# A change to a kernel

A Trainium2 kernel in raw Bass. Each change is traced through the code before it is run; then its result is given, and at the end why.

## The inputs

From the reference program:

~~~python
kernel_name = 'mk_adaln_d1_jaxref_r8_c24b73'
~~~

The reference program's inputs, by name, type and shape:

~~~text
L0_attn_x: float32 [4, 512, 256]
L0_attn_wq: float32 [256, 256]
L0_attn_wk: float32 [256, 256]
L0_attn_wv: float32 [256, 256]
L0_attn_wo: float32 [256, 256]
L0_ffn_gate_w: float32 [32, 256]
L0_ffn_gate_up_proj: float32 [32, 192, 256]
L0_ffn_down_proj: float32 [32, 256, 96]
L0_ffn_shared_gate_w: float32 [512, 256]
L0_ffn_shared_up_w: float32 [512, 256]
L0_ffn_shared_down_w: float32 [256, 512]
L0_ffn_shared_expert_gate_w: float32 [1, 256]
L0_c: float32 [4, 256]
L0_wmod: float32 [256, 1536]
~~~

## The kernel

This version passes the check below. Parts that the changes do not touch are left out, as marked.

~~~python
from contextlib import ExitStack
import concourse.bass as bass
from concourse import mybir
ALU = mybir.AluOpType
ACT = mybir.ActivationFunctionType
AXX = mybir.AxisListType.X
F32 = mybir.dt.float32
F32R = mybir.dt.float32r
I32 = mybir.dt.int32
U32 = mybir.dt.uint32
P = 128
B, S, D = 4, 512, 256
H, HD = 16, 16
KD = D // P
TJ = S // P
NT = B * TJ
G = 4
NG = H // G
E, TOPK, DM, DS = 32, 4, 96, 512
CAP = P + B * S
MT = B * S * TOPK // P + E
ROW = D + 2
SKIP = 1 << 20
NY = B * S * TOPK
EPS = 1e-5
XP = 8
YP = 4
CR = 8
WP = 6
class Steps:
    def __init__(self, eng, sem):
        self.eng, self.sem, self.n = eng, sem, 0
    def did(self, ins):
        ins.then_inc(self.sem, 1)
        self.n += 1
    def wait(self):
        self.eng.wait_ge(self.sem, self.n)
    def then(self, ins):
        self.did(ins)
        self.wait()
class Turn:
    LEAD = ("TP0", "TP1", "QK0", "QK1", "QK2", "QK3", "V0", "V1", "MAX3")
    FIRST = {"MAX0": 0, "TP0": 1, "TP1": 3, "QK0": 5, "QK1": 7, "MAX1": 8, "MOD0": 9, "MOD1": 11, "V0": (13, 15),
             "MAX2": 16, "MODT": 17, "QK2": (19, 21), "QK3": 23, "MAX3": 24, "V1": (27, 29), "NT0": 30, "NT1": 31}
    MIDDLE = {"MAX0": 0, "QK0": 1, "WO0": 3, "WO1": 5, "MAX1": 8, "QK1": 9, "V0": (11, 13), "HT0": 14, "HT1": 15,
              "MAX2": 16, "LOG": 17, "QK2": (19, 21), "QK3": 23, "MAX3": 24, "RANK": 25, "V1": (27, 29), "NT0": 30, "NT1": 31}
    LAST = {"MAX0": 0, "WO0": 3, "WO1": 5, "MAX1": 8, "HT0": 12, "HT1": 13, "LOG": 15, "MAX2": 16, "RANK": 20}
    WHEN = {"NORM": (10, 11, 12, 13), "TOP": 18, "EXPERTS": 19, "SHIFT": 20, "EXPS": 21, "ONE": 21, "CHOICE": 22, "BEFORE": 23,
            "WEIGHTS": 25, "RANKED": 26, "SLOTS": 27, "ENDED": 28}
    WHEN_LAST = {"NORM": (10, 10, 11, 11), "TOP": 16, "EXPERTS": 16, "SHIFT": 16, "EXPS": 17, "ONE": 17, "CHOICE": 17, "BEFORE": 18,
                 "WEIGHTS": 19, "RANKED": 20, "SLOTS": 20, "ENDED": 21}
    def __init__(self, b, kinds, used):
        self.b, self.kinds = b, kinds
        self.att, self.pre, self.post, self.mod, self.fill = (kind in kinds for kind in ("att", "pre", "post", "mod", "fill"))
        self.next = "next" in kinds
        self.uses, self.places = {}, {}
        if b < 0:
            for n, name in enumerate(self.LEAD):
                self.take(name, n % 2, used)
        elif self.att:
            half = 0
            for name, place in (self.FIRST if self.mod else self.LAST if self.fill else self.MIDDLE).items():
                if self.next or not name.startswith("NT"):
                    places = place if isinstance(place, tuple) else (place,)
                    self.places[name] = places
                    if self.fill and places[0] >= 16:
                        half = 1 - half
                    self.take(name, half, used)
    def at(self, name, place):
        return name in self.places and self.places[name][-1] == place
    def now(self, name, place):
        return (self.WHEN_LAST if self.fill else self.WHEN).get(name) == place
    def halves(self, name, place):
        places = self.places.get(name, ())
        if place not in places:
            return ()
        return (0, 1) if len(places) == 1 else (places.index(place),)
    def take(self, name, m, used):
        self.uses[name] = (m, used[m])
        used[m] += 1
    def use(self, name):
        return self.uses[name]
class Finish(Turn):
    CHAIN = {1: ("WO0", "WO1"), 6: ("HT0", "HT1"), 7: ("LOG",), 10: ("RANK", "CNT"), 15: ("TAB",)}
    def __init__(self, b, used):
        super().__init__(b, {"finish"}, used)
        self.post = True
        self.shared = []
        for s in range(B - 1):
            self.shared += [f"SG0@{s}", f"SG1@{s}"] + ([f"SD0@{s - 1}", f"SD1@{s - 1}"] if s else []) + [f"SU0@{s}", f"SU1@{s}"]
            for c in range(2, 4):
                self.shared += [f"SG{c}@{s}", f"SU{c}@{s}"]
        self.shared += [f"SG0@{B - 1}", f"SG1@{B - 1}"]
        chain = 0
        for n, name in enumerate(self.shared):
            self.take(name, 2 + n % 4, used)
            for own in self.CHAIN.get(n, ()):
                self.take(own, chain % 2, used)
                chain += 1
class Late(Turn):
    BANKS = (4, 5, 0, 1)
    def __init__(self, b, used):
        super().__init__(b, {"late"}, used)
        s = B - 1
        self.shared = [f"SD0@{s - 1}", f"SD1@{s - 1}", f"SU0@{s}", f"SU1@{s}", f"SG2@{s}", f"SU2@{s}", f"SG3@{s}", f"SU3@{s}", f"SD0@{s}", f"SD1@{s}"]
        for n, name in enumerate(self.shared):
            self.take(name, self.BANKS[n % 4], used)
def adaln_moe_kernel(nc, x_in, wq, wk, wv, wo, gate, up, down, sgate, sup, sdown, c_in, wmod_in, out):
    ctx = ExitStack()
    with ctx:
        def sb(name, shape, dt=F32):
            return ctx.enter_context(nc.sbuf_tensor(name, shape, dt))
        def sem(name):
            return ctx.enter_context(nc.semaphore(name))
        def overlay(*stages):
            made, ends = [], []
            for specs in stages:
                with ExitStack() as here:
                    for name, shape, dt in specs:
                        made.append(here.enter_context(nc.sbuf_tensor(name, shape, dt)))
# ... lines 121 to 123 left out
        q_rows, k_rows, probs, v_ext, h2_even, mod_rows, up_sb, down_sb, comb = overlay(
            [("q_rows", [P, 2, NG, S], F32), ("k_rows", [P, 2, NG, S], F32), ("probs", [P, 2 * G, S], F32),
             ("v_ext", [P, 2, TJ, H, 32], F32), ("h2_even", [P, TJ, ROW], F32), ("mod_rows", [B, 4, D], F32)],
            [("up_sb", [P, KD * E * 2 * DM], F32), ("down_sb", [DM, E * D], F32)],
            [("comb", [P, NT, TOPK * D], F32)])
# ... lines 129 to 174 left out
        tails = sb("tails", [P, NT, TOPK, 2])
        dest = sb("dest", [P, 2 * XP], I32)
        lg = sb("lg", [P, TJ, E + 1])
        v8 = sb("v8", [P, TJ, 8])
        i8 = sb("i8", [P, TJ, 8], U32)
        z4, s4, sgt = (sb(n, [P, TJ]) for n in ("z4", "s4", "sgt"))
        p4, e4 = sb("p4", [P, TJ, TOPK]), sb("e4", [P, TJ, TOPK])
        sg = sb("sg", [P, NT])
        before = sb("before", [P, TJ + 1, E])
        slot_f = sb("slot_f", [P, TJ * TOPK])
        slot_i = sb("slot_i", [P, TJ * TOPK], I32)
        ntile, ctile = sb("ntile", [P, E]), sb("ctile", [P, E])
        tcol = sb("tcol", [P, 6])
        tcol2 = sb("tcol2", [P, 2])
        ps = ctx.enter_context(nc.psum_tensor("ps", [P, 8, 512], F32))
        xs = nc.dram_tensor("dispatched", [E * CAP + P, ROW], F32, kind="Internal").ap()
        yk = nc.dram_tensor("results", [NY, D], F32, kind="Internal").ap()
        modd = nc.dram_tensor("modulation", [B, 4, D], F32, kind="Internal").ap()
        mod_ld, qkv_ld, w_ld, sh_ld, up_ld = (sem(n) for n in ("mod_ld", "qkv_ld", "w_ld", "sh_ld", "up_ld"))
        x_ld = [sem(f"x_ld{i}") for i in range(B)]
        pool_s, dve_s, consts = sem("pool_s"), sem("dve_s"), sem("consts")
        c_exp, c_ready, stats, rstd_s, nmr_s, modT_ps, modT_s = (
            sem(n) for n in ("c_exp", "c_ready", "stats", "rstd_s", "nmr_s", "modT_ps", "modT_s"))
        mod_rows_s, modd_s, mod_b_ld, wo_g_s, modT2_s = (sem(n) for n in ("mod_rows_s", "modd_s", "mod_b_ld", "wo_g_s", "modT2_s"))
        xn_ready = sem("xn_ready")
        misc_full = [sem(f"misc{m}_full") for m in range(6)]
        misc_free = [sem(f"misc{m}_free") for m in range(6)]
        q_clear, ones_ld = sem("q_clear"), sem("ones_ld")
        rows_ld = [sem(f"rows_ld{g}") for g in range(NG)]
        sc_full, max_done, maxrow = sem("sc_full"), sem("max_done"), sem("maxrow")
        st_full, exp_done, pv_done, o_free, oT_s = (sem(n) for n in ("st_full", "exp_done", "pv_done", "o_free", "oT_s"))
        stats2, pow_s, rstd2_s, tanh_s = sem("stats2"), sem("pow_s"), sem("rstd2_s"), sem("tanh_s")
        rows_done, ex_in, ex_out, chosen_s, slots_s = (
            sem(n) for n in ("rows_done", "ex_in", "ex_out", "chosen_s", "slots_s"))
        h2_norm, weights_s = (sem(n) for n in ("h2_norm", "weights_s"))
        disp = [sem(f"disp{j}") for j in range(TJ)]
        tcol_s, tab_s, pad_s = sem("tcol_s"), sem("tab_s"), sem("pad_s")
        xe_ld = [sem(f"xe_ld{i}") for i in range(XP)]
        t_full, t_done, u_full, esilu_s, hid_s, ht_full, ht_done, y_full, y_done = (
            sem(n) for n in ("t_full", "t_done", "u_full", "esilu_s", "hid_s", "ht_full", "ht_done", "y_full", "y_done"))
        y_out = [sem(f"y_out{i}") for i in range(YP)]
        comb_ld = [sem(f"comb_ld{i}") for i in range(NT)]
        part_s, sum_full, prod_s, x3_done, stored, late_s = (sem(n) for n in ("part_s", "sum_full", "prod_s", "x3_done", "stored", "late_s"))
        passed = sem("passed")
        SC, ST, O, MISC = (0, 1, 2), (3, 4, 7), 5, (6, 7, 0, 1, 2, 3)
        used = [0] * len(MISC)
        lead = Turn(-1, {"pre"}, used)
        turns = [Turn(0, {"att", "pre", "mod", "next"}, used)]
        for b in range(1, B):
            turns.append(Turn(b, {"att", "post", "fill"} if b == B - 1 else {"att", "pre", "post"} if b == B - 2 else
                              {"att", "pre", "post", "next"}, used))
        fin = Finish(B, used)
        turn_of = dict(zip(range(-1, B + 1), [lead, *turns, fin]))
        all_uses = list(used)
        late = Late(B + 1, used)
        PAIRS = MT // 2
        WO_G_AT = (18, 20, 22, 26)
        ONE = P // G - 1
        def apart(eng):
            eng.sem_inc(passed, 1)
        def full(eng, t, name):
            m, n = t.use(name)
            eng.wait_ge(misc_full[m], n + 1)
            return ps[:, MISC[m], :]
        def frees(ins, t, name):
            ins.then_inc(misc_free[t.use(name)[0]], 1)
        def written(eng, t, name):
            m, n = t.use(name)
            eng.wait_ge(misc_free[m], n + 1)
        def above(eng, sem_, value):
            if value > 0:
                eng.wait_ge(sem_, value)
        def shared_turn(name):
            return fin if name in fin.uses else late
        def h2_columns(s, k):
            return h2T[:, s, k, :] if s < B - 1 else h2T_late[:, k, :]
        def st_bank(b, g, n):
            if b == B - 1 and g >= 2:
                return (ST[0:2] + SC)[(16 * (g - 2) + n) % 5]
            return ST[(16 * NG * b + 16 * g + n) % 3]
        def head(g, i):
            return 2 * G * (g // 2) + 2 * i + g % 2
        block = ctx.enter_context(nc.Block())
        @block.sync
        def _(sp):
            sp.dma_start(cT[:, :].rearrange("p (k b) -> p k b", k=KD), c_in.rearrange("(k p) b -> p k b", p=P)).then_inc(mod_ld, 16)
            sp.dma_start(wmod[:, :, 0:2 * D], wmod_in[:, 0:2 * D].rearrange("(k p) n -> p k n", p=P)).then_inc(mod_ld, 16)
            for w_d, w_s in ((wq, wq_sb), (wk, wk_sb), (wv, wv_sb)):
                sp.dma_start(w_s[:, :, :], w_d.rearrange("(k p) n -> p k n", p=P)).then_inc(qkv_ld, 16)
            def place_rows(t, c, g):
                n = t.b + 1
                m, u = t.use(f"QK{c}")
                sp.wait_ge(misc_free[m], u + 1)
                above(sp, st_full, 64 * (n - 2) + 16 * g + 16 if n >= 2 else 0)
                rows = (q_rows, k_rows)[c % 2]
                for i in range(G):
                    at = 32 * i + HD * (g % 2)
                    sp.dma_start(rows[32 * i:32 * i + HD, n % 2, g, :], qk_raw[at:at + HD, c, :]).then_inc(rows_ld[g], 16)
            def max_rows(t, g):
                m, n = t.use(f"MAX{g}")
                sp.wait_ge(misc_free[m], n + 1)
                for qt in range(TJ):
                    sp.dma_start(q_rows[ONE:P:P // G, (t.b + (g + 1) // NG) % 2, (g + 1) % NG, qt * P:(qt + 1) * P],
                                 neg_max[G * qt:G * qt + G, :]).then_inc(maxrow, 16)
            def modulation_out():
                sp.wait_ge(mod_rows_s, 2)
                sp.dma_start(modd[:, :, :], mod_rows[:, :, :]).then_inc(modd_s, 16)
                sp.wait_ge(modd_s, 16)
                sp.dma_start(gate_b[:, :, :], modd[:, 0, :].partition_broadcast(P)).then_inc(mod_b_ld, 16)
                sp.dma_start(mod_b[:, :].rearrange("p (b n) -> p b n", b=B),
                             modd[:, 1:4, :].rearrange("b f d -> b (f d)").partition_broadcast(P)).then_inc(mod_b_ld, 16)
            def pad(first, last):
                for e in range(first, last):
                    sp.dma_start(xs[e * CAP:e * CAP + P, :], pad_rows[:, :]).then_inc(pad_s, 16)
            def turn(t):
                max_rows(t, 0)
                if t.pre:
                    place_rows(t, 0, 0)
                    place_rows(t, 0, 1)
                if t.mod:
                    place_rows(t, 1, 0)
                    place_rows(t, 1, 1)
                max_rows(t, 1)
                if t.mod:
                    modulation_out()
                elif t.pre:
                    place_rows(t, 1, 0)
                    place_rows(t, 1, 1)
                if t.pre:
                    pad(11 * t.b, 11 * t.b + 11)
                max_rows(t, 2)
                if t.pre:
                    for c in (2, 3):
                        for g in (2, 3):
                            place_rows(t, c, g)
                    max_rows(t, 3)
            sp.wait_ge(consts, 3)
            sp.wait_ge(q_clear, 1)
            sp.dma_start(k_rows[ONE:P:P // G, :, :, :].rearrange("p w g n -> p (w g n)"),
                         v_ext[0:G, :, :, :, :].rearrange("p w j h d -> p (w j h d)")).then_inc(ones_ld, 16)
            for g in range(NG):
                for c in range(2):
                    place_rows(lead, 2 * (g // 2) + c, g)
            sp.dma_start(wmod[:, :, 2 * D:6 * D], wmod_in[:, 2 * D:6 * D].rearrange("(k p) n -> p k n", p=P)).then_inc(w_ld, 16)
            for w_d, w_s in ((wo, wo_sb), (gate, gate_sb)):
                sp.dma_start(w_s[:, :, :], w_d.rearrange("(k p) n -> p k n", p=P)).then_inc(w_ld, 16)
            max_rows(lead, 3)
            for w_d, w_s in ((sgate, sgate_sb), (sup, sup_sb), (sdown, sdown_sb)):
                sp.dma_start(w_s[:, :, :], w_d.rearrange("(k p) n -> p k n", p=P)).then_inc(sh_ld, 16)
            for t in turns:
                turn(t)
            parts = 0
            def paced():
                above(sp, up_ld, 16 * parts)
            sp.wait_ge(pv_done, 4 * NG * B)
            n = E * 2 * DM // WP
            for k in range(KD):
                for w in range(WP):
                    paced()
                    sp.dma_start(up_sb[:, k * E * 2 * DM + w * n:k * E * 2 * DM + w * n + n],
                                 up[k * P:(k + 1) * P, w * n:w * n + n]).then_inc(up_ld, 16)
                    parts += 1
            for j in range(TJ):
                sp.wait_ge(disp[j], 16 * TOPK * (B - 1))
            n = E // 4 * D
            for w in range(4):
                paced()
                sp.dma_start(down_sb[:, w * n:w * n + n], down[:, w * n:w * n + n]).then_inc(up_ld, 16)
                parts += 1
            sp.wait_ge(pad_s, 16 * (E + 1))
            sp.wait_ge(tab_s, 1)
            for j in range(TJ):
                sp.wait_ge(disp[j], 16 * B * TOPK)
            written(sp, fin, f"SU3@{B - 2}")
            def load_pair(q, r):
                for half in range(2):
                    at = sp.value_load(tab[0:1, bass.ds(P + 2 * q + half, 1)], min_val=0, max_val=E * CAP)
                    sp.dma_start(xe[:, 2 * r + half, :], xs[bass.ds(at, P), :]).then_inc(xe_ld[r], 16)
            for r in range(XP):
                load_pair(r, r)
            with sp.Fori(1, PAIRS // XP, 1) as i:
                for r in range(XP):
                    sp.wait_ge(y_out[r % YP], 32 * (XP // YP * (i - 1) + r // YP + 1))
                    apart(sp)
                    load_pair(XP * i + r, r)
            for r in range(YP):
                sp.wait_ge(y_out[r], 32 * (PAIRS // YP))
            for t in range(NT):
                sp.dma_start(comb[:, t, :], yk[t * P * TOPK:(t + 1) * P * TOPK, :].rearrange(
                    "(p k) d -> p (k d)", k=TOPK)).then_inc(comb_ld[t], 16)
        @block.gpsimd
        def _(pool):
# ... lines 367 to 386 left out
            def deviations(lo, hi, turn):
                pool.wait_ge(stats, turn)
                st.then(pool.tensor_scalar(veps[:, lo:hi], mv[:, lo:hi, 1], EPS, None, ALU.add))
                pool.tensor_tensor(rstd[:, lo:hi], veps[:, lo:hi], mhalf[:, lo:hi], ALU.pow).then_inc(rstd_s, 1)
                pool.wait_ge(rstd_s, turn)
# ... lines 392 to 395 left out
            def deviations2(t):
                pool.wait_ge(stats2, t.b)
                pool.tensor_tensor(rstd2[:, :], veps[:, 0:TJ], mhalf[:, 0:TJ], ALU.pow).then_inc(pow_s, 1)
                pool.wait_ge(pow_s, t.b)
# ... lines 400 to 439 left out
            for t in range(NT):
                if t == NT - TJ:
                    pool.wait_ge(late_s, 2)
                pool.wait_ge(prod_s, t + 1)
                pool.tensor_tensor(x[:, t * D:(t + 1) * D], x[:, t * D:(t + 1) * D], y_sb[:, t % CR, :], ALU.add).then_inc(x3_done, 1)
                pool.wait_ge(x3_done, t + 1)
        @block.scalar
        def _(act):
            def load_x(b):
                act.dma_start(x[:, b * TJ * D:(b + 1) * TJ * D].rearrange("p (j d) -> p j d", d=D),
                              x_in[b].rearrange("(j p) d -> p j d", p=P)).then_inc(x_ld[b], 16)
            load_x(0)
            act.wait_ge(mod_ld, 32)
            act.activation(ctmp[:, :], cT[:, :], ACT.Exp, scale=-1.0).then_inc(c_exp, 1)
            for b in range(1, B):
                load_x(b)
            def normalise(t, js=range(TJ)):
                n = t.b + 1
                for j in js:
                    act.activation(xn[:, j, :], x[:, bass.ds((TJ * n + j) * D, D)], ACT.Identity,
                                   scale=rstd[:, bass.ds(TJ * n + j, 1)], bias=nmr[:, bass.ds(TJ * n + j, 1)]).then_inc(xn_ready, 1)
            def to_hT(t, name, n):
                k = int(name[2])
                frees(act.activation(hT[:, k, :], full(act, t, name), ACT.Identity,
                                     scale=modT[:, bass.ds((2 + k) * B + n, 1)], bias=modT[:, bass.ds(k * B + n, 1)]), t, name)
            def raw_qk(t, c):
                src = full(act, t, f"QK{c}")
                if c == 0:
                    for g in range(NG):
                        above(act, rows_ld[g], 128 * (t.b + 1))
                frees(act.activation(qk_raw[:, c, :], src, ACT.Copy), t, f"QK{c}")
# ... lines 471 to 478 left out
            def negate_max(t, g):
                src = full(act, t, f"MAX{g}")
                above(act, maxrow, 64 * (NG * t.b + g + 1))
                frees(act.activation(neg_max[:, :], src[0:TJ * G, 0:P], ACT.Copy, scale=-1.0), t, f"MAX{g}")
            def copy_out(t, name, to, part=None):
                src = full(act, t, name)
                frees(act.activation(to, src if part is None else part(src), ACT.Copy), t, name)
# ... lines 486 to 494 left out
            def h2T_out(t, k):
                s = t.b - 1
                src = full(act, t, f"HT{k}")
                if s == 0:
                    act.wait_ge(modT2_s, 1)
                frees(act.activation(h2_columns(s, k), src, ACT.Identity, scale=modT2[:, bass.ds((2 + k) * B + s, 1)],
                                     bias=modT2[:, bass.ds(k * B + s, 1)]), t, f"HT{k}")
# ... lines 502 to 510 left out
            def expert_weights(t):
                act.wait_ge(ex_in, 2 * t.b)
                act.activation(ex[:, :, :], ex[:, :, :], ACT.Exp).then_inc(ex_out, 1)
                act.activation(sgt[:, :], lg[:, :, E], ACT.Exp, scale=-1.0).then_inc(ex_out, 1)
            def logits_out(t):
                copy_out(t, "LOG", lg[:, :, :],
                         lambda s: s[:, 0:TJ * 64].rearrange("p (j e) -> p j e", j=TJ)[:, :, 0:E + 1])
# ... lines 518 to 542 left out
            def turn(t):
                for g in range(NG):
                    for u in range(16):
                        act.wait_ge(st_full, 64 * t.b + 16 * g + u + 1)
                        if u % 4 == 0:
                            above(act, pv_done, 16 * t.b + 4 * g + u // 4 - 1)
                        act.activation(probs[:, u % 8, :], ps[:, st_bank(t.b, g, u), :], ACT.Exp).then_inc(exp_done, 1)
                        if u % 2:
                            between(t, 8 * g + u // 2)
            def finish(t):
                for c in range(3):
                    tanh_gate(0, c)
                second_norm(t, range(TJ))
                tanh_gate(0, 3)
                for k in range(KD):
                    h2T_out(t, k)
                logits_out(t)
                tanh_gate(1, 0)
                expert_weights(t)
                for k in range(5, 4 * B - 2):
                    tanh_gate(k // 4, k % 4)
# ... lines 564 to 578 left out
            def silu(q, r):
                act.wait_ge(u_full, q + 1)
                above(act, hid_s, q - 1)
                act.activation(e_silu[:, r % 2, :].rearrange("p (h n) -> p h n", h=2),
                               ps[:, 2 + r % 2, 0:4 * DM].rearrange("p (h n) -> p h n", h=2)[:, :, 0:DM], ACT.Silu).then_inc(esilu_s, 1)
            def result_out(q, r, i=0):
                act.wait_ge(y_full, q + 1)
                above(act, y_out[r % YP], 32 * (XP // YP * i + r // YP))
                y_at = 2 * (r % YP)
                act.activation(y_sb[:, y_at:y_at + 2, :].rearrange("p h d -> p (h d)"), ps[:, 6 + r % 2, :],
                               ACT.Copy).then_inc(y_done, 1)
            def hidden_out(q, r):
                act.wait_ge(ht_full, q + 1)
                above(act, y_full, q - 1)
                act.activation(e_hidT[:, r % 2, :], ps[0:DM, 4 + r % 2, 0:2 * P], ACT.Copy).then_inc(ht_done, 1)
            def slot(i, q, r, begun, ended=0):
                if begun >= 1 and ended < 1:
# ... lines 596 to 609 left out
            for t in range(NT):
                act.wait_ge(x3_done, t + 1)
                b, j = divmod(t, TJ)
                act.dma_start(out[b, j * P:(j + 1) * P, :], x[:, t * D:(t + 1) * D]).then_inc(stored, 16)
            act.wait_ge(stored, 16 * NT)
        @block.tensor
        def _(pe):
            pe.wait_ge(mod_ld, 32)
            pe.wait_ge(c_ready, 1)
            for c in range(2 * KD):
# ... lines 620 to 624 left out
            def claim(t, name):
                m, n = t.use(name)
                above(pe, misc_free[m], n)
                return ps[:, MISC[m], :]
            def filled(ins, t, name):
                ins.then_inc(misc_full[t.use(name)[0]], 1)
            def rows_to_columns(t, name, src, k):
                bank = claim(t, name)
                for j in range(TJ):
                    mm = pe.transpose(bank[:, j * P:(j + 1) * P], src[:, j, k * P:(k + 1) * P], ident[:, :])
                filled(mm, t, name)
# ... lines 636 to 664 left out
            def turn_max(t, g):
                pe.wait_ge(max_done, 64 * t.b + 16 * g + 32)
                bank = claim(t, f"MAX{g}")
                filled(pe.transpose(bank[0:TJ * G, 0:P], max_q[:, (g + 1) % 2, :, :].rearrange("p q i -> p (q i)"), ident[:, :]), t, f"MAX{g}")
# ... lines 669 to 707 left out
            def modulate(t, s):
                if s == 0:
                    pe.wait_ge(w_ld, 48)
                bank = claim(t, f"MOD{s}")
                for k in range(KD):
# ... lines 713 to 731 left out
            def ranks(t):
                pe.wait_ge(chosen_s, t.b)
                bank = claim(t, "RANK")
                pe.matmul(bank[:, 0:TJ * E], upper[:, :], chosen[:, :, :], start=True, stop=False)
                filled(pe.matmul(bank[:, 0:TJ * E], ones[:, :], before[:, 0:TJ, :], start=False, stop=True), t, "RANK")
            def counts(t):
                filled(pe.matmul(claim(t, "CNT")[:, 0:E], ones[:, :], before[:, TJ, :], start=True, stop=True), t, "CNT")
            def table(t):
                pe.wait_ge(tcol_s, 1)
                bank = claim(t, "TAB")
                for c in range(2):
                    mm = pe.matmul(bank[0:1, c * P:(c + 1) * P], tcol2[:, c:c + 1], ident[:, :], start=True, stop=True)
                filled(mm, t, "TAB")
            def shared(name):
                t = shared_turn(name)
                s, c = int(name[4]), int(name[2])
                if name[1] == "D":
                    if c == 0:
                        written(pe, shared_turn(f"SU3@{s}"), f"SU3@{s}")
                    bank = claim(t, name)
                    for j in (2 * c, 2 * c + 1):
                        for f in range(4):
                            mm = pe.matmul(bank[:, (j % 2) * D:(j % 2 + 1) * D], sh_hidT[:, f, j * P:(j + 1) * P], sdown_sb[:, f, :],
                                           start=(f == 0), stop=(f == 3))
                else:
                    bank = claim(t, name)
                    w = sgate_sb if name[1] == "G" else sup_sb
                    for k in range(KD):
                        mm = pe.matmul(bank, w[:, k, c * P:(c + 1) * P], h2_columns(s, k), start=(k == 0), stop=(k == KD - 1))
                filled(mm, t, name)
# ... lines 762 to 793 left out
            def tokens_to_columns(t, name, n):
                pe.wait_ge(xn_ready, TJ * n + TJ)
                rows_to_columns(t, name, xn, int(name[2]))
            def turn(t):
                for g in range(NG):
                    step = 2 if g < 2 or t.pre else 4
                    for u in range(0, 16, step):
                        for n in range(u, u + step):
                            scoreT(t.b, g, n)
                        if step == 2:
                            for n in (u, u + 1):
                                if g < 2:
                                    score(t.b, g + 2, n)
                                else:
                                    score(t.b + 1, g - 2, n)
                        for n in range(u, u + step, 2):
                            between(t, 8 * g + n // 2)
            def finish(t):
                values(B - 1, 3, TJ - 1)
                for n, name in enumerate(t.shared):
                    shared(name)
                    if n == 1:
                        for m in range(2):
                            project_o(t, m)
                    if n == 6:
                        pe.wait_ge(h2_norm, TJ * t.b)
                        for k in range(KD):
                            rows_to_columns(t, f"HT{k}", h2[(t.b - 1) % 2], k)
                    if n == 7:
                        logits(t)
                    if n == 10:
                        ranks(t)
                        counts(t)
                    if n == 15:
                        table(t)
            for k in range(KD):
                tokens_to_columns(lead, f"TP{k}", 0)
            pe.wait_ge(qkv_ld, 48)
            for c in range(4):
                project_qk(lead, c)
            for n in range(16):
                score(0, 0, n, SC + ST[0:2])
                if n in (3, 7):
                    project_v(lead, n // 4)
            turn_max(lead, 3)
            for n in range(16):
                score(0, 1, n, SC + ST[0:2])
            pe.wait_ge(max_done, 32)
            pe.wait_ge(ones_ld, 16)
            turn(turns[0])
            pe.wait_ge(sh_ld, 48)
            for t in turns[1:]:
                turn(t)
            finish(fin)
            for m in (0, 1, 2, 3):
                pe.wait_ge(misc_free[m], all_uses[m])
            pe.wait_ge(up_ld, 16 * (KD * WP + 4))
            pe.wait_ge(tab_s, 1)
            def experts(w):
                word = pe.value_load(tab[0:1, bass.ds(w, 1)], min_val=0, max_val=(1 << 20) - 1)
                return [pe.snap((word >> (5 * n)) & 31) for n in range(4)]
            def turn_rows(i, q, r):
                pe.wait_ge(xe_ld[r], 32 * i + 32)
                above(pe, t_done, q - 1)
                for half in range(2):
                    for k in range(KD):
                        mm = pe.transpose(ps[:, r % 2, (2 * half + k) * P:(2 * half + k + 1) * P],
                                          xe[:, 2 * r + half, k * P:(k + 1) * P], ident[:, :])
                mm.then_inc(t_full, 1)
            def widen(q, r, es):
                pe.wait_ge(t_done, q + 1)
                if isinstance(q, int) and q == 0:
                    for m in (4, 5):
                        pe.wait_ge(misc_free[m], all_uses[m])
                above(pe, hid_s, q - 1)
                for half in range(2):
                    for k in range(KD):
                        mm = pe.matmul(ps[:, 2 + r % 2, 2 * DM * half:2 * DM * (half + 1)],
                                       xeT[:, r % 2, (2 * half + k) * P:(2 * half + k + 1) * P],
                                       up_sb[:, bass.ds(es[half] * (2 * DM) + k * E * 2 * DM, 2 * DM)],
                                       start=(k == 0), stop=(k == KD - 1))
                mm.then_inc(u_full, 1)
            def turn_hidden(q, r):
                pe.wait_ge(hid_s, q + 1)
                above(pe, ht_done, q - 1)
                for half in range(2):
                    mm = pe.transpose(ps[0:DM, 4 + r % 2, half * P:(half + 1) * P],
                                      e_hid[:, r % 2, half * DM:(half + 1) * DM], ident[:, :])
                mm.then_inc(ht_full, 1)
            def narrow(q, r, es):
                pe.wait_ge(ht_done, q + 1)
                above(pe, y_done, q - 1)
                for half in range(2):
                    mm = pe.matmul(ps[:, 6 + r % 2, half * D:(half + 1) * D], e_hidT[:, r % 2, half * P:(half + 1) * P],
                                   down_sb[:, bass.ds(es[half] * D, D)], start=True, stop=True)
                mm.then_inc(y_full, 1)
            def slots(i, rs, begun, more):
                es = {}
                def known(r):
                    w = r // 2
                    if w not in es:
                        es[w] = experts(XP // 2 * i + w)
                    return es[w][2 * (r % 2):2 * (r % 2) + 2]
                for r in rs:
                    q = XP * i + r
                    old = r if begun is None else begun
                    if more:
                        turn_rows(i, q, r)
                    if old >= 1 and (more or r < 1):
                        widen(q - 1, r - 1, known(r - 1))
                    if more:
                        known(r)
                    if old >= 2 and (more or r < 2):
                        turn_hidden(q - 2, r - 2)
                    if old >= 3:
                        narrow(q - 3, r - 3, known(r - 3))
            slots(0, range(XP), None, True)
            with pe.Fori(1, PAIRS // XP, 1) as i:
                slots(i, range(XP), XP, True)
            slots(PAIRS // XP, range(3), XP, False)
            pe.wait_ge(hid_s, PAIRS)
            for name in late.shared[0:2]:
                shared(name)
            pe.wait_ge(y_done, PAIRS)
            for name in late.shared[2:8]:
                shared(name)
            pe.wait_ge(t_done, PAIRS)
            for n in range(NT // 2):
                t = 2 * n
                if n in (2, 3):
                    shared(f"SD{n - 2}@{B - 1}")
                pe.wait_ge(comb_ld[t], 16)
                if n >= 2:
                    pe.wait_ge(prod_s, 2 * n - 3)
                for k in range(TOPK):
                    mm = pe.matmul(ps[:, n % 2, 0:D], ident[:, :], comb[:, t, k * D:(k + 1) * D], start=(k == 0), stop=(k == TOPK - 1))
                mm.then_inc(sum_full, 1)
        @block.vector
        def _(dve):
            st = Steps(dve, dve_s)
            def statistics(lo, hi):
                for t in range(lo, hi):
                    if t % TJ == 0:
                        dve.wait_ge(x_ld[t // TJ], 16)
                    st.did(dve.bn_stats(bn[:, t, :], x[:, t * D:(t + 1) * D]))
                st.wait()
                for t in range(lo, hi):
                    ins = dve.bn_aggr(mv[:, t, :], bn[:, t, :])
                ins.then_inc(stats, 1)
            def minus_mean_over_deviation(lo, hi, turn):
                dve.wait_ge(rstd_s, turn)
                dve.scalar_tensor_tensor(out=nmr[:, lo:hi], in0=mv[:, lo:hi, 0], scalar=-1.0, in1=rstd[:, lo:hi],
                                         op0=ALU.mult, op1=ALU.mult).then_inc(nmr_s, 1)
# ... lines 947 to 953 left out
            dve.wait_ge(modT_ps, 1)
            st.then(dve.tensor_copy(modT[:, 0:KD * B], ps[:, 0, 0:KD * B]))
            dve.tensor_scalar(modT[:, KD * B:], ps[:, 0, KD * B:2 * KD * B], 1.0, None, ALU.add).then_inc(modT_s, 1)
            def score_max(b, g, n, banks=SC):
                qt, i = n // G, (n + 2) % G
                dve.wait_ge(sc_full, 64 * b + 16 * g + n + 1)
                dve.tensor_reduce(max_q[:, g % 2, qt, i:i + 1], ps[:, banks[(16 * g + n) % len(banks)], :], AXX, ALU.max).then_inc(max_done, 1)
            def heads_turned(b, g):
                st.wait()
                dve.wait_ge(pv_done, 16 * b + 4 * g + 4)
                dve.transpose(o_rows[:, :, :].rearrange("p q d -> p (q d)"), ps[:, O, :]).then_inc(o_free, 1)
            def heads_normalised(b, g):
                dve.wait_ge(o_free, NG * b + g + 1)
                st.then(dve.reciprocal(rsum[:, :], o_rows[:, :, HD]))
                st.did(dve.tensor_tensor(o_norm[:, :, HD * (g % 2):HD * (g % 2) + HD], o_rows[:, :, 0:HD],
                                         rsum[:, :].unsqueeze(2).to_broadcast([P, S // 32, HD]), ALU.mult))
            def heads_back(c):
                st.wait()
                dve.transpose(oT[:, c, :], o_norm[:, :, :].rearrange("p q d -> p (q d)")).then_inc(oT_s, 1)
            def guarded_gate(to, src):
                sign, size = gtmp[0:B, 0, :], gtmp[0:B, 1, :]
                st.then(dve.tensor_scalar(sign, src, 0.0, 2.0, ALU.is_ge, ALU.mult))
                st.then(dve.tensor_scalar(sign, sign, -1.0, None, ALU.add))
                st.then(dve.tensor_tensor(size, src, sign, ALU.mult))
                st.did(dve.scalar_tensor_tensor(out=to, in0=size, scalar=0.25, in1=sign, op0=ALU.max, op1=ALU.mult))
            def modulation(t, s):
                if s == 0:
                    dve.wait_ge(w_ld, 48)
                bank = full(dve, t, f"MOD{s}")
                if s == 0:
# ... lines 984 to 986 left out
                    written(dve, t, "MOD0")
                else:
                    guarded_gate(mod_rows[:, 3, :], bank[0:B, D:2 * D])
                    frees(dve.tensor_scalar(mod_rows[:, 2, :], bank[0:B, 0:D], 1.0, None, ALU.add), t, "MOD1")
# ... lines 991 to 993 left out
            def gated_wo(b):
                dve.wait_ge(mod_b_ld, 32)
                for k in range(KD):
                    ins = dve.tensor_tensor(wo_g[:, (b * KD + k) * D:(b * KD + k + 1) * D], wo_sb[:, k, :], gate_b[:, b, :], ALU.mult)
                if b == B - 1:
                    ins.then_inc(wo_g_s, 1)
            def modulation_columns(t):
                bank = full(dve, t, "MODT")
                st.then(dve.tensor_copy(modT2[:, 0:KD * B], bank[:, 0:KD * B]))
                frees(dve.tensor_scalar(modT2[:, KD * B:], bank[:, KD * B:2 * KD * B], 1.0, None, ALU.add), t, "MODT")
                written(dve, t, "MODT")
                dve.sem_inc(modT2_s, 1)
            def residual(t, m):
                bank = full(dve, t, f"WO{m}")
                two = x[:, bass.ds((t.b - 1) * (TJ * D) + 2 * m * D, 2 * D)]
                frees(dve.tensor_tensor(two, bank, two, ALU.add), t, f"WO{m}")
            def statistics2(t, m):
                p = t.b - 1
                written(dve, t, f"WO{m}")
                for j in (2 * m, 2 * m + 1):
                    st.did(dve.bn_stats(bn[:, j, :], x[:, bass.ds((TJ * p + j) * D, D)]))
            def variances2(t):
                st.wait()
                for j in range(TJ):
                    st.did(dve.bn_aggr(mv2[:, j, :], bn[:, j, :]))
                st.wait()
                dve.tensor_scalar(veps[:, 0:TJ], mv2[:, :, 1], EPS, None, ALU.add).then_inc(stats2, 1)
            def minus_mean2(t):
                dve.wait_ge(pow_s, t.b)
                dve.scalar_tensor_tensor(out=nmr2[:, :], in0=mv2[:, :, 0], scalar=-1.0, in1=rstd2[:, :],
                                         op0=ALU.mult, op1=ALU.mult).then_inc(rstd2_s, 1)
            def top_logits(t):
                written(dve, t, "LOG")
                for j in range(TJ):
                    st.did(dve.max(v8[:, j, :], lg[:, j, 0:E]))
            def top_experts(t):
                st.wait()
                for j in range(TJ):
                    st.did(dve.max_index(i8[:, j, :], v8[:, j, :], lg[:, j, 0:E]))
            def shifted_logits(t):
                top = v8[:, :, 0:1]
                dve.tensor_tensor(ex[:, :, 0:E], lg[:, :, 0:E], top.to_broadcast([P, TJ, E]), ALU.subtract).then_inc(ex_in, 1)
                dve.tensor_tensor(ex[:, :, E:E + TOPK], v8[:, :, 0:TOPK], top.to_broadcast([P, TJ, TOPK]),
                                  ALU.subtract).then_inc(ex_in, 1)
            def choices_of_one(t):
                st.wait()
                st.then(dve.tensor_copy(e4[:, :, :], i8[:, :, 0:TOPK]))
                st.then(dve.tensor_tensor(onehot[:, :, :], iota_ef[:, :].unsqueeze(1).to_broadcast([P, TJ * TOPK, E]),
                                          e4[:, :, :].rearrange("p j k -> p (j k)").unsqueeze(2).to_broadcast([P, TJ * TOPK, E]),
                                          ALU.is_equal))
            def choices(t):
                st.did(dve.tensor_copy(before[:, 0, :], before[:, TJ, :]))
                st.did(dve.tensor_reduce(chosen[:, :, :], onehot[:, :, :].rearrange("p (j k) e -> p j e k", k=TOPK), AXX, ALU.add))
            def counts_before(t):
                st.wait()
                for j in range(TJ - 1):
                    st.then(dve.tensor_tensor(before[:, j + 1, :], before[:, j, :], chosen[:, j, :], ALU.add))
                dve.tensor_tensor(before[:, TJ, :], before[:, TJ - 1, :], chosen[:, TJ - 1, :], ALU.add).then_inc(chosen_s, 1)
# ... lines 1052 to 1065 left out
            def ranks_out(t):
                bank = full(dve, t, "RANK")
                frees(dve.tensor_tensor(rank[:, :, :], bank[:, 0:TJ * E].rearrange("p (j e) -> p j e", e=E),
                                        base_f[:, :].unsqueeze(1).to_broadcast([P, TJ, E]), ALU.add), t, "RANK")
            def slots(t):
                written(dve, t, "RANK")
                st.did(dve.tensor_tensor(picked[:, :, :].rearrange("p (j k) e -> p j k e", k=TOPK),
                                          onehot[:, :, :].rearrange("p (j k) e -> p j k e", k=TOPK),
                                          rank[:, :, :].unsqueeze(2).to_broadcast([P, TJ, TOPK, E]), ALU.mult))
# ... lines 1075 to 1106 left out
            def pack_table(t):
# ... lines 1108 to 1114 left out
                dve.tensor_copy(tab[:, P:2 * P], tabf[:, P:2 * P]).then_inc(tab_s, 1)
            def shared(name):
                t = shared_turn(name)
                s, c = int(name[4]), int(name[2])
                bank = full(dve, t, name)
                if name[1] == "G":
                    dve.wait_ge(tanh_s, 4 * s + c + 1)
                    frees(dve.scalar_tensor_tensor(out=sh_tanh[:, c % 2, :], in0=sh_tanh[:, c % 2, :], scalar=1.0, in1=bank,
                                                   op0=ALU.add, op1=ALU.mult), t, name)
                elif name[1] == "U":
                    gate_of = f"SG{c}@{s}"
                    written(dve, shared_turn(gate_of), gate_of)
                    if s == 0 and c == 0:
                        for g in range(NG):
                            dve.wait_ge(rows_ld[g], 128 * B)
                    frees(dve.tensor_tensor(sh_hidT[:, c, :], sh_tanh[:, c % 2, :], bank, ALU.mult), t, name)
                else:
                    for j in (2 * c, 2 * c + 1):
                        ins = dve.scalar_tensor_tensor(out=gtmp[:, j % 2, :], in0=bank[:, (j % 2) * D:(j % 2 + 1) * D],
                                                       scalar=sg[:, TJ * s + j:TJ * s + j + 1],
                                                       in1=mod_b[:, (3 * s + 2) * D:(3 * s + 3) * D], op0=ALU.mult, op1=ALU.mult)
                        if j % 2:
                            frees(ins, t, name)
                        else:
                            st.did(ins)
                    st.wait()
                    written(dve, t, name)
                    two = x[:, (TJ * s + 2 * c) * D:(TJ * s + 2 * c + 2) * D]
                    st.then(dve.tensor_tensor(two, two, gtmp[:, :, :].rearrange("p j d -> p (j d)"), ALU.add))
                    if t is late and s == B - 1:
                        dve.sem_inc(late_s, 1)
# ... lines 1146 to 1199 left out
            def turn(t):
                for g in range(NG):
                    for u in range(16):
                        if g < 2:
                            score_max(t.b, g + 2, u)
                        elif t.pre:
                            score_max(t.b + 1, g - 2, u)
                        if u % 2:
                            between(t, 8 * g + u // 2)
            def finish(t):
                heads_turned(B - 1, 3)
                heads_normalised(B - 1, 3)
                heads_back(1)
                for n, name in enumerate(t.shared):
                    shared(name)
                    if n == 1:
                        residual(t, 0)
                        statistics2(t, 0)
                        residual(t, 1)
                        statistics2(t, 1)
                        variances2(t)
                        minus_mean2(t)
                    if n == 7:
                        top_logits(t)
                        top_experts(t)
                        shifted_logits(t)
                        choices_of_one(t)
                        choices(t)
                        counts_before(t)
                    if n == 8:
                        weights(t)
                        weights_end(t)
                    if n == 10:
                        ranks_out(t)
                        slots(t)
                        slots_out(t)
                    if n == 12:
                        tile_table(t)
                    if n == 15:
                        pack_table(t)
# ... lines 1240 to 1252 left out
            def columns_out(q, r):
                dve.wait_ge(t_full, q + 1)
                above(dve, u_full, q - 1)
                dve.tensor_copy(xeT[:, r % 2, :], ps[:, r % 2, :]).then_inc(t_done, 1)
            def gated(q, r):
                dve.wait_ge(esilu_s, q + 1)
                above(dve, ht_full, q - 1)
                dve.tensor_copy(dest[:, 2 * r:2 * r + 2], xe[:, 2 * r:2 * r + 2, D])
                for half in range(2):
                    ins = dve.scalar_tensor_tensor(
                        out=e_hid[:, r % 2, half * DM:(half + 1) * DM], in0=ps[:, 2 + r % 2, (2 * half + 1) * DM:(2 * half + 2) * DM],
                        scalar=xe[:, 2 * (r % XP) + half, D + 1:D + 2], in1=e_silu[:, r % 2, half * DM:(half + 1) * DM],
                        op0=ALU.mult, op1=ALU.mult)
                ins.then_inc(hid_s, 1)
            for r in range(XP):
                columns_out(r, r)
                if r:
                    gated(r - 1, r - 1)
            with dve.Fori(1, PAIRS // XP, 1) as i:
                for r in range(XP):
                    columns_out(XP * i + r, r)
                    gated(XP * i + r - 1, (r - 1) % XP)
            gated(PAIRS - 1, XP - 1)
            def gated_sum(t, total):
                b = t // TJ
                if t >= CR:
                    dve.wait_ge(x3_done, t - CR + 1)
                dve.tensor_tensor(y_sb[:, t % CR, :], total, mod_b[:, (3 * b + 2) * D:(3 * b + 3) * D], ALU.mult).then_inc(prod_s, 1)
            for name in late.shared[0:8]:
                shared(name)
            for n in range(NT // 2):
                odd = 2 * n + 1
                if n in (3, 4):
                    dve.wait_ge(prod_s, 2 * n)
                    shared(f"SD{n - 3}@{B - 1}")
                four = comb[:, odd, :]
                dve.wait_ge(comb_ld[odd], 16)
                st.then(dve.tensor_tensor(four[:, 0:2 * D], four[:, 0:2 * D], four[:, 2 * D:4 * D], ALU.add))
                dve.tensor_tensor(four[:, 0:D], four[:, 0:D], four[:, D:2 * D], ALU.add).then_inc(part_s, 1)
                dve.wait_ge(sum_full, n + 1)
                gated_sum(2 * n, ps[:, n % 2, 0:D])
                dve.wait_ge(part_s, n + 1)
                gated_sum(odd, four[:, 0:D])
def kernel(**inputs):
    import numpy as _np
    import concourse.bacc as _bacc
    from concourse import mybir as _mybir
    from concourse.bass_utils import run_bass_kernel_spmd as _run
    i = {k[3:]: _np.asarray(v) for k, v in inputs.items()}
    arrays = {
        "x": i["attn_x"],
        "wq": i["attn_wq"].T, "wk": i["attn_wk"].T, "wv": i["attn_wv"].T, "wo": i["attn_wo"].T,
        "gate": _np.concatenate([i["ffn_gate_w"], i["ffn_shared_expert_gate_w"]], axis=0).T,
        "up": i["ffn_gate_up_proj"].transpose(2, 0, 1).reshape(D, E * 2 * DM),
        "down": i["ffn_down_proj"].transpose(2, 0, 1).reshape(DM, E * D),
        "sgate": i["ffn_shared_gate_w"].T, "sup": i["ffn_shared_up_w"].T, "sdown": i["ffn_shared_down_w"].T,
        "c": i["c"].T, "wmod": i["wmod"],
    }
    arrays = {f"in_{k}": _np.ascontiguousarray(v) for k, v in arrays.items()}
    nc = _bacc.Bacc("TRN2", target_bir_lowering=False, num_devices=1)
    args = [nc.dram_tensor(k, v.shape, _mybir.dt.from_np(v.dtype), kind="ExternalInput").ap() for k, v in arrays.items()]
    out = nc.dram_tensor("out", (B, S, D), _mybir.dt.float32, kind="ExternalOutput").ap()
    adaln_moe_kernel(nc, *args, out)
    r = _run(nc, [arrays], core_ids=[0])
    return r.results[0]["out"]
~~~

## The check

Each version is built for the chip and then run in the instruction-level simulator with its race detector on. The run must end, and the outputs must be finite and agree with the reference within bounds. A version can fail by a data race, a semaphore race, a deadlock, NaN or inf, wrong values, a read of memory that it has not written, or a refusal by the build. The simulator fills memory that was never written with NaN and refuses most reads of bytes that still belong to an earlier tile.

## Change 1, to the kernel above

~~~diff
--- before.py
+++ after.py
@@ -27,6 +27,7 @@
 YP = 4
 CR = 8
 WP = 6
+BY_PE = (8, 10, 12, 14)
 class Steps:
     def __init__(self, eng, sem):
         self.eng, self.sem, self.n = eng, sem, 0
@@ -214,7 +215,7 @@
             sem(n) for n in ("t_full", "t_done", "u_full", "esilu_s", "hid_s", "ht_full", "ht_done", "y_full", "y_done"))
         y_out = [sem(f"y_out{i}") for i in range(YP)]
         comb_ld = [sem(f"comb_ld{i}") for i in range(NT)]
-        part_s, sum_full, prod_s, x3_done, stored, late_s = (sem(n) for n in ("part_s", "sum_full", "prod_s", "x3_done", "stored", "late_s"))
+        sum_full, prod_s, x3_done, stored, late_s = (sem(n) for n in ("sum_full", "prod_s", "x3_done", "stored", "late_s"))
         passed = sem("passed")
         SC, ST, O, MISC = (0, 1, 2), (3, 4, 7), 5, (6, 7, 0, 1, 2, 3)
         used = [0] * len(MISC)
@@ -325,7 +326,7 @@
                 turn(t)
             parts = 0
             def paced():
-                above(sp, up_ld, 16 * parts)
+                above(sp, up_ld, 16 * (parts - 1))
             sp.wait_ge(pv_done, 4 * NG * B)
             n = E * 2 * DM // WP
             for k in range(KD):
@@ -918,13 +919,12 @@
             for name in late.shared[2:8]:
                 shared(name)
             pe.wait_ge(t_done, PAIRS)
-            for n in range(NT // 2):
-                t = 2 * n
-                if n in (2, 3):
-                    shared(f"SD{n - 2}@{B - 1}")
+            for c in range(2):
+                shared(f"SD{c}@{B - 1}")
+            for n, t in enumerate(BY_PE):
                 pe.wait_ge(comb_ld[t], 16)
                 if n >= 2:
-                    pe.wait_ge(prod_s, 2 * n - 3)
+                    pe.wait_ge(prod_s, BY_PE[n - 2] + 1)
                 for k in range(TOPK):
                     mm = pe.matmul(ps[:, n % 2, 0:D], ident[:, :], comb[:, t, k * D:(k + 1) * D], start=(k == 0), stop=(k == TOPK - 1))
                 mm.then_inc(sum_full, 1)
@@ -1278,21 +1278,20 @@
                 if t >= CR:
                     dve.wait_ge(x3_done, t - CR + 1)
                 dve.tensor_tensor(y_sb[:, t % CR, :], total, mod_b[:, (3 * b + 2) * D:(3 * b + 3) * D], ALU.mult).then_inc(prod_s, 1)
-            for name in late.shared[0:8]:
-                shared(name)
-            for n in range(NT // 2):
-                odd = 2 * n + 1
-                if n in (3, 4):
-                    dve.wait_ge(prod_s, 2 * n)
-                    shared(f"SD{n - 3}@{B - 1}")
-                four = comb[:, odd, :]
-                dve.wait_ge(comb_ld[odd], 16)
-                st.then(dve.tensor_tensor(four[:, 0:2 * D], four[:, 0:2 * D], four[:, 2 * D:4 * D], ALU.add))
-                dve.tensor_tensor(four[:, 0:D], four[:, 0:D], four[:, D:2 * D], ALU.add).then_inc(part_s, 1)
-                dve.wait_ge(sum_full, n + 1)
-                gated_sum(2 * n, ps[:, n % 2, 0:D])
-                dve.wait_ge(part_s, n + 1)
-                gated_sum(odd, four[:, 0:D])
+            cuts = {0: (0, 6), 1: (6, 8), 4: (8, 9), 6: (9, 10)}
+            for t in range(NT):
+                for name in late.shared[slice(*cuts.get(t, (0, 0)))]:
+                    shared(name)
+                if t in BY_PE:
+                    n = BY_PE.index(t)
+                    dve.wait_ge(sum_full, n + 1)
+                    gated_sum(t, ps[:, n % 2, 0:D])
+                else:
+                    four = comb[:, t, :]
+                    dve.wait_ge(comb_ld[t], 16)
+                    st.then(dve.tensor_tensor(four[:, 0:2 * D], four[:, 0:2 * D], four[:, 2 * D:4 * D], ALU.add))
+                    st.then(dve.tensor_tensor(four[:, 0:D], four[:, 0:D], four[:, D:2 * D], ALU.add))
+                    gated_sum(t, four[:, 0:D])
 def kernel(**inputs):
     import numpy as _np
     import concourse.bacc as _bacc
~~~

### Trace

1. The diff, hunk by hunk.
- Adds `BY_PE = (8, 10, 12, 14)`.
- Drops the semaphore `part_s`.
- `paced()` on SP now waits `up_ld >= 16 * (parts - 1)` instead of `16 * parts`. It touches `up_ld`, `up_sb`, `down_sb`.
- PE tail: `SD0@3` and `SD1@3` move ahead of the sums. PE sums only tiles 8, 10, 12, 14 into `ps[:, n % 2, 0:D]`, with a new `prod_s` wait. It touches banks 0, 1, 6, 7, `comb_ld`, `sum_full`.
- DVE tail: one loop over t = 0..15, the `late.shared` names spread by `cuts`, and the waits `dve.wait_ge(prod_s, 2 * n)` removed. It touches `gtmp`, `sh_tanh`, `sh_hidT`, `x`, `y_sb`, `comb`, `late_s`, `x3_done`.

2. `part_s`. Its two printed uses were in the replaced DVE block. The second add now runs under `st.then`, which waits on `dve_s` before `gated_sum` reads `four[:, 0:D]`. That read is ordered.

3. `up_ld`, by hand. There are KD * WP = 12 loads of `up_sb` and 4 of `down_sb`, 16 parts, each `.then_inc(up_ld, 16)`. The total 256 matches `pe.wait_ge(up_ld, 16 * (KD * WP + 4))`.
- Before: part 0 has no wait, part 1 waits for 16, part 2 for 32, part 15 for 240. At each wait for 16p exactly p DMAs have been issued, so 16p is their full sum and one DMA is in flight at a time.
- After: part 0 gives -16 and part 1 gives 0, and `above` emits no wait for either. Parts 0 and 1 are issued back to back on one semaphore.
- Part 2 waits `up_ld >= 16`, with two DMAs outstanding and a possible total of 32.
- Part 8 waits for 112 with 8 issued (possible 128). Part 15 waits for 224 with 15 issued (possible 240).

4. Can different increments meet the wait for 16? The Trainium skill, DMA: Bandwidth & Descriptors, states that a DMA's 16 is made of +1 writes from engines that finish independently. It also states that HWDGE completion is not FIFO per issuing engine, and that with two DMAs in flight on one semaphore the later one's early completions can fill the count. So 16 can be all of part 0, all of part 1, or eight from each. No line between the two `dma_start` calls orders them: the last wait before them is `sp.wait_ge(pv_done, 4 * NG * B)`, ahead of both. The `disp[j]` waits come after part 11 and do not concern `up_ld`. The wait at part 2 is ambiguous on every schedule, and so are the waits of parts 3 to 15.

5. Does the ambiguity expose data? The parts write disjoint column ranges: n = 6144 / 6 = 1024 columns of `up_sb`, and 2048 columns of `down_sb`. PE reads them only after 256, the full total, which no partial mix can meet. The data is safe; the fault lies in the wait itself.

6. Late bank map. `BANKS = (4, 5, 0, 1)` index `MISC = (6, 7, 0, 1, 2, 3)`. Names 0..9 land on PSUM banks 2, 3, 6, 7, 2, 3, 6, 7, 2, 3. Step 1 listed banks 6 and 7 for the moved names, which is wrong: `SD0@3` (n = 8) and `SD1@3` (n = 9) use banks 2 and 3. Neither meets the sum banks 0 and 1.

7. Can PE and DVE block each other? PE's `SD0@3` needs `written(pe, ..., "SU3@3")` and the free of `SG2@3` on bank 2.
- DVE at t = 0 runs names 0..5, then waits `comb_ld[0]`, which SP issues after the `y_out` waits, independent of PE's tail.
- At t = 1 DVE runs `SG3@3` and `SU3@3`, which PE filled after claims freed at t = 0. That releases `SD0@3`.
- `SD1@3` claims bank 3, freed by `SU2@3` at t = 0.
- DVE takes `SD0@3` at t = 4 and `SD1@3` at t = 6. Each adds one to `late_s`, so Pool's `wait_ge(late_s, 2)` at t = 12 is met.
- DVE at t = 8 waits `x3_done >= 1`, and at t = 15 `x3_done >= 8`. Pool gives these after `prod_s` 1 and 8, with no need for `late_s`.
No cycle forms.

8. Sum banks. n = 0 writes bank 0 for t = 8 after `pe.wait_ge(t_done, PAIRS)`, which covers the last `columns_out` reads. n = 1 writes bank 1 for t = 10. n = 2 (t = 12, bank 0) waits `prod_s >= 9`. `prod_s` still counts in t order, so 9 is the completion of `gated_sum(8)`, the reader of bank 0. n = 3 waits 11, which is `gated_sum(10)`. DVE waits `sum_full >= n + 1` before each read. Both directions are closed. All 16 tiles are summed once, four on PE and twelve on DVE.

9. The removed `dve.wait_ge(prod_s, 2 * n)`. What did it guard? The neighbour before `shared("SD0@3")` at t = 4 is `gated_sum(3)`, which writes `y_sb[:, 3, :]` and reads `comb` and `mod_b`. The shared step writes `gtmp` and `x` tiles 12, 13, then 14, 15 at t = 6. The previous readers of `gtmp` ended under `st.then`. `y_sb` and `gtmp` are declared in lines left out, so an overlay between them cannot be checked. On the printed lines the buffers differ.

10. `x` between DVE and Pool. `SD0@2` and `SD1@2` write tiles 8..11 at t = 0 under `st.then`, before the first `prod_s`. Pool's add on tile 8 waits `prod_s >= 9`. Tiles 12..15 wait on `late_s`, raised after an `st.then`. These are ordered.

11. `y_sb` slots. DVE's first write at t = 0 follows `comb_ld[0]`, which follows all `y_out` counts. For t >= 8 the slot `t % CR` waits `x3_done >= t - 7`, Pool's read of the same slot. New operands are SBUF fp32, with one PSUM input at most per DVE instruction.

12. Weighing. The tail rewrite closes on every printed line, with one open point in step 9 that comes late in the run. The `paced()` change comes earlier, just after attention, and holds on every schedule: `up_ld >= 16` is waited for with two unordered DMAs adding to it. The forecast is a semaphore race on `up_ld` at the third load of `up_sb`.

Verdict before the run: it fails with a semaphore race (chance of passing: 17 in 100).

### Result

The version failed with a semaphore race.

~~~text
SemaphoreRace: SP (I-364) waits for semaphore $104 up_ld >= 16, which can be met by SP (I-361) (incremented it to 16) and also by SP (I-362) (incremented it to 32): on hardware the wait may pass after either.
~~~

## Trying a fix

Steps 3 and 4 found it: part 2 (I-364) waits `up_ld >= 16`, which part 0 (I-361) or part 1 (I-362) can meet. A repair must give the two loads in flight separate semaphores, so each wait counts every increment issued on its own; parts 3 to 15 need it too.

~~~diff
--- before.py
+++ after.py
@@ -192,5 +192,6 @@
         yk = nc.dram_tensor("results", [NY, D], F32, kind="Internal").ap()
         modd = nc.dram_tensor("modulation", [B, 4, D], F32, kind="Internal").ap()
-        mod_ld, qkv_ld, w_ld, sh_ld, up_ld = (sem(n) for n in ("mod_ld", "qkv_ld", "w_ld", "sh_ld", "up_ld"))
+        mod_ld, qkv_ld, w_ld, sh_ld = (sem(n) for n in ("mod_ld", "qkv_ld", "w_ld", "sh_ld"))
+        up_ld = [sem(f"up_ld{i}") for i in range(2)]
         x_ld = [sem(f"x_ld{i}") for i in range(B)]
         pool_s, dve_s, consts = sem("pool_s"), sem("dve_s"), sem("consts")
@@ -327,5 +328,5 @@
             parts = 0
             def paced():
-                above(sp, up_ld, 16 * (parts - 1))
+                above(sp, up_ld[parts % 2], 16 * (parts // 2))
             sp.wait_ge(pv_done, 4 * NG * B)
             n = E * 2 * DM // WP
@@ -334,5 +335,5 @@
                     paced()
                     sp.dma_start(up_sb[:, k * E * 2 * DM + w * n:k * E * 2 * DM + w * n + n],
-                                 up[k * P:(k + 1) * P, w * n:w * n + n]).then_inc(up_ld, 16)
+                                 up[k * P:(k + 1) * P, w * n:w * n + n]).then_inc(up_ld[parts % 2], 16)
                     parts += 1
             for j in range(TJ):
@@ -341,5 +342,5 @@
             for w in range(4):
                 paced()
-                sp.dma_start(down_sb[:, w * n:w * n + n], down[:, w * n:w * n + n]).then_inc(up_ld, 16)
+                sp.dma_start(down_sb[:, w * n:w * n + n], down[:, w * n:w * n + n]).then_inc(up_ld[parts % 2], 16)
                 parts += 1
             sp.wait_ge(pad_s, 16 * (E + 1))
@@ -849,5 +850,6 @@
             for m in (0, 1, 2, 3):
                 pe.wait_ge(misc_free[m], all_uses[m])
-            pe.wait_ge(up_ld, 16 * (KD * WP + 4))
+            for i in range(2):
+                pe.wait_ge(up_ld[i], 16 * (KD * WP + 4) // 2)
             pe.wait_ge(tab_s, 1)
             def experts(w):
~~~

Part p now waits for all p // 2 earlier loads on its own semaphore, so part p - 2 has landed while part p - 1 may be in flight. Each semaphore ends at 128, and PE waits for both. One semaphore is added where `part_s` was dropped. The remaining risks are a left-out use of `up_ld` and a fault in the new tail, such as an overlay of `gtmp`; a pass is likely. Chance of passing: 86 in 100.

The patched version passed the check.

The run confirms that the patch cures the race: each wait asks for everything issued so far on its semaphore, and PE awaits both totals. Two loads can still be in flight, and the only line of the change that is replaced is `above(sp, up_ld, 16 * (parts - 1))`. The try's "must" is too strong: separate semaphores keep two loads in flight, but restoring `16 * parts` would also end the race, with one load in flight at a time. The pass covers the tail rewrite in the simulator only, since the patched version was not run on a chip. The printed lines show no other place to mend.

## Why change 1 failed

The rule that decides the case: for a wait for at least a count that DMAs in flight are to meet, a DMA's increment that the wait does not count is safe only when it is ordered after the wait or after the increments that are counted. The second load's increments are ordered after neither. The original kernel was protected by `16 * parts`, always the full sum issued, so no uncounted increment was in flight.

On a chip (not run) the printed code loses only pacing: the parts write disjoint columns, and PE reads them after the full 256, so the data is not exposed.

The trace in hindsight. Steps 3 and 4 decided it. Step 1 is false in "It touches banks 0, 1, 6, 7": `SD0@3` and `SD1@3` use banks 2 and 3, as step 6 corrected. Step 9 rested on left-out declarations of `y_sb` and `gtmp`. The patch changes only `up_ld` lines, so the patched version keeps the tail rewrite without `dve.wait_ge(prod_s, 2 * n)`; that doubt is settled for the simulator, not for a chip.

To carry over. When a change loosens a pacing wait so that more DMAs are in flight, check for every wait on their semaphore that each increment it does not count is ordered after the wait or after the increments it counts. Where nothing orders the DMAs in flight, the wait must ask for the full sum issued on its semaphore. The Trainium skill, DMA: Bandwidth & Descriptors, asks for one semaphore per in-flight slot.
